# A change to a kernel

A Trainium2 kernel in raw Bass. Each change is traced through the code before it is run; then its result is given, and at the end why.

## The inputs

From the reference program:

~~~python
kernel_name = 'mk_gnn_resnorm_d2_gnn_r64_92fd05'
~~~

The reference program's inputs, by name, type and shape:

~~~text
x: float32 [100000, 64]
src: int32 [50000]
dst: int32 [50000]
edge_weight: float32 [50000]
L0_gnn_W1: float32 [64, 64]
L0_gnn_W2: float32 [64, 64]
L0_gnn_b1: float32 [1, 64]
L0_gnn_b2: float32 [1, 64]
L1_gnn_W1p: float32 [64, 64]
L1_gnn_b1p: float32 [64]
L1_gnn_W2p: float32 [64, 64]
L1_gnn_b2p: float32 [64]
L1_gnn_W1u: float32 [128, 64]
L1_gnn_b1u: float32 [64]
L1_gnn_W2u: float32 [64, 64]
L1_gnn_b2u: float32 [64]
~~~

## The kernel

This version passes the check below. Parts that the changes do not touch are left out, as marked.

~~~python
import numpy as np
import concourse.bass as bass
from concourse import mybir
from contextlib import ExitStack
F32 = mybir.dt.float32
I32 = mybir.dt.int32
ALU = mybir.AluOpType
ACT = mybir.ActivationFunctionType
AX_X = mybir.AxisListType.X
P = 128
D = 64
WT = 4
G = 8
R = WT + G
CR = P * G
GH = G // 2
M8 = D + 1
PAD = 640
ZR = 32
JOIN = 4
L2_EPS = 1e-12
LN_EPS = 1e-5
SLOPE = 0.2
RSQRT_SEED = 0x5F3759DF
def wait(eng, sem, n):
    if n > 0:
        eng.wait_ge(sem, n)
def lies(count, i, ring):
    return len(range(i, count, ring))
def gnn_kernel(nc, x, src, dst, edge_weight, w1a, w2a, b1a, b2a, w1p, b1p, w2p, b2p, w1u, b1u, w2u, b2u, out):
    N = x.shape[0]
    E = src.shape[0]
    EC = E // P
    ER = E - EC * P
    NWIN = -(-E // (WT * P))
    TILES = NWIN * WT
    assert EC < TILES
    NCH = -(-N // CR)
    TAIL = N - (NCH - 1) * CR
    TG = next(g for g in range(G, 0, -1) if TAIL % g == 0 and TAIL // g <= P)
    TP = TAIL // TG
    STEPS = max(NWIN, NCH)
    EARLY = 28 * WT
    BEFORE_SCATTER = 3
    SPAN = ((1, 2, 3, 4), tuple(b % JOIN + 1 for b in range(WT)))
    JW = sum(SPAN[1])
    table = nc.dram_tensor("table", (3 * N + PAD, D), F32, kind="Internal").ap()
    state = nc.dram_tensor("state", (2 * N + PAD, D), F32, kind="Internal").ap()
    joins = nc.dram_tensor("joins", (NWIN, JW, P, P), F32, kind="Internal").ap()
    table_rows = table[0:3 * N, :].rearrange("(n a) f -> n (a f)", a=3)
    state_rows = state[0:2 * N, :].rearrange("(n a) f -> n a f", a=2)
    def chunk(rows, c):
        at = c * CR
        p, g = (TP, TG) if c == NCH - 1 else (P, G)
        return rows[at:at + p * g], p, g
    def clearing():
        at = 0
        while at < N:
            left = min(N - at, P * ZR)
            p = next(p for p in range(P, 0, -1) if left % p == 0 and left // p <= ZR)
            yield at, p, left // p
            at += left
    ctx = ExitStack()
    with ctx:
        def sb(name, shape, dt=F32, c=ctx):
            return c.enter_context(nc.sbuf_tensor(name, shape, dt))
        def pb(name, c, banks=1):
            return c.enter_context(nc.psum_tensor(name, [P, 512] if banks == 1 else [P, banks, 512], F32))
        def sem(name, c=ctx):
            return c.enter_context(nc.semaphore(name))
# ... lines 71 to 99 left out
        def first_edges():
            c = ExitStack()
            with c:
                XR, TR, MR = 4, 4, 3
# ... lines 104 to 112 left out
                earlier = sb("earlier", [P, WT * P], F32, c)
# ... lines 114 to 127 left out
                COARSE = EARLY // WT // 4 * 4
                RING = 12
                def arrival(k):
                    if k < COARSE:
                        return k // 4, 16 * WT * 4
                    pair = (k - COARSE) // 2
                    of = min(2, NWIN - COARSE - 2 * pair)
                    return COARSE // 4 + pair % RING, 16 * WT * (2 * (pair // RING) + of)
# ... lines 136 to 147 left out
                def block_of(n, k, b):
                    at = sum(SPAN[n][0:b])
                    return weigh[n][k % 2][:, at * P:(at + SPAN[n][b]) * P]
                with nc.Block(no_gpsimd_drain=True) as block:
                    @block.sync
                    def _(sp):
                        def load_x(c):
                            of, p, g = chunk(x, c)
                            wait(sp, centred, c - XR + 1)
                            wait(sp, copied, c - XR + 1)
                            sp.dma_start(xin[c % XR][0:p, 0:g, :], of.rearrange("(g p) f -> p g f", g=g)).then_inc(x_in[c % XR], 16)
                        def store_rows(c):
                            to, p, g = chunk(table_rows[:, D:3 * D], c)
                            sp.wait_ge(centred, c + 1)
                            sp.wait_ge(copied, c + 1)
                            sp.dma_start(to.rearrange("(g p) f -> p g f", g=g),
                                         rows2[c % TR][0:p, 0:g, :, :].rearrange("p g a f -> p g (a f)")).then_inc(built[c % TR], 16)
                        def clear(rows, at, p, g, done):
                            sp.dma_start(rows[at:at + p * g, :].rearrange("(p g) f -> p g f", g=g), zeros[0:p, 0:g, :]).then_inc(done, 16)
                        sp.wait_ge(prepared, 1)
                        sp.dma_start(node[0][:, 0:EC], src[0:EC * P].rearrange("(p t) -> p t", p=P)).then_inc(loaded, 16)
                        if ER:
                            sp.dma_start(node[0][0:ER, EC:EC + 1], src[EC * P:E].rearrange("(p t) -> p t", t=1)).then_inc(loaded, 16)
                        for t, s in ((node[1], dst), (ew, edge_weight)):
                            sp.dma_start(t[:, 0:EC], s[0:EC * P].rearrange("(p t) -> p t", p=P)).then_inc(loaded2, 16)
                            if ER:
                                sp.dma_start(t[0:ER, EC:EC + 1], s[EC * P:E].rearrange("(p t) -> p t", t=1)).then_inc(loaded2, 16)
                        sp.wait_ge(prepared, 2)
                        pad = zeros[:, 0:PAD // P, :].rearrange("p r f -> p (r f)")
                        sp.dma_start(table[3 * N:3 * N + PAD, :].rearrange("(p r) f -> p (r f)", p=P), pad).then_inc(zeroed3, 16)
                        for c0 in range(XR):
                            load_x(c0)
                        for piece in clearing():
                            clear(table_rows[:, 0:D], *piece, zeroed3)
                        sp.dma_start(state[2 * N:2 * N + PAD, :].rearrange("(p r) f -> p (r f)", p=P), pad).then_inc(zeroed, 16)
                        sp.wait_ge(prepared, 3)
                        for to, of in weight_loads:
                            sp.dma_start(to, of).then_inc(weights_in, 16)
                        later = list(clearing())
                        for c0 in range(NCH):
                            store_rows(c0)
                            if c0 + XR < NCH:
                                load_x(c0 + XR)
                            if c0 % 3 == 2 and c0 // 3 < len(later):
                                clear(state_rows[:, 1, :], *later[c0 // 3], zeroed)
                        for piece in later[(NCH - 3) // 3 + 1:]:
                            clear(state_rows[:, 1, :], *piece, zeroed)
                        for s in range(TR):
                            sp.wait_ge(built[s], 16 * lies(NCH, s, TR))
                        sp.wait_ge(zeroed, 16 * (1 + len(later)))
                        sp.wait_ge(weights_in, 16 * len(weight_loads))
                    @block.gpsimd
                    def _(pool):
                        def gather(i):
                            pool.indirect_dma_start(out=xg[:, i, :], out_offset=None, in_=x[:, :],
                                                    in_offset=bass.IndirectOffsetOnAxis(ap=node[0][:, i:i + 1], axis=0),
                                                    ).then_inc(gathered[arrival(i // WT)[0]], 16)
                        def upto(k):
                            return min(EARLY + (TILES - EARLY) * k // (NWIN - 4), TILES)
                        def scatter(k):
                            pool.wait_ge(taken, k + 1)
                            pool.wait_ge(indexed, k + 1)
                            wait(pool, scattered, 16 * WT * k)
                            for b in range(WT):
                                i = k * WT + b
                                pool.indirect_dma_start(out=table[:, :], out_offset=bass.IndirectOffsetOnAxis(ap=sidx[0][:, i:i + 1], axis=0),
                                                        in_=ms[k % MR][:, b, :], in_offset=None, compute_op=ALU.add,
                                                        ).then_inc(scattered, 16)
                        pool.memset(ident[:, :], 0.0).then_inc(masks, 1)
                        pool.memset(earlier[:, :], 1.0).then_inc(masks, 1)
                        pool.wait_ge(masks, 2)
                        pool.affine_select(out=ident[:, :], in_=ident[:, :], compare_op=ALU.not_equal, fill=1.0, base=0,
                                           pattern=[[-1, P]], channel_multiplier=1).then_inc(masks, 1)
                        pool.affine_select(out=earlier[:, (WT - 1) * P:WT * P], in_=earlier[:, (WT - 1) * P:WT * P],
                                           compare_op=ALU.is_gt, fill=0.0, base=0, pattern=[[-1, P]], channel_multiplier=1
                                           ).then_inc(masks, 1)
                        pool.iota(trash_i[:, :], pattern=[[P, WT]], base=0, channel_multiplier=1).then_inc(masks, 1)
                        pool.wait_ge(loaded, 16 * (1 + (ER > 0)))
                        for i in range(EARLY):
                            gather(i)
                        pool.wait_ge(zeroed3, 16 * (1 + len(list(clearing()))))
                        for k in range(NWIN):
                            scatter(k)
                            for i in range(upto(k), upto(k + 1)):
                                gather(i)
                        pool.wait_ge(scattered, 16 * TILES)
                    @block.tensor
                    def _(pe):
                        def spread_rows(n, k):
                            q = turn[n, k]
                            if k >= 2:
                                pe.wait_ge(counted, turn[n, k - 2] + 1)
                            for b in range(WT):
                                i = k * WT + b
                                last = pe.transpose(rowp[n][k % 2][:, b * P:(b + 1) * P], key[n][:, i:i + 1].to_broadcast([P, P]),
                                                    ident[:, :])
                            last.then_inc(rows_up, 1)
                        def join(k):
                            pe.wait_ge(weighed, turn[0, k] + 1)
                            q, landed = arrival(k)
                            pe.wait_ge(gathered[q], landed)
                            wait(pe, taken, k - 1)
                            for a in range(WT):
                                for b in range(a, WT):
                                    last = pe.matmul(sums[k % 2][:, a * D:(a + 1) * D], block_of(0, k, b)[:, a * P:(a + 1) * P],
                                                     xg[:, k * WT + b, :], start=b == a, stop=b == WT - 1)
                            last.then_inc(summed, 1)
                        pe.wait_ge(masks, 5)
                        pe.wait_ge(padded, 2)
                        for n, k in order:
                            spread_rows(n, k)
                            if n == 0 and k >= 1:
                                join(k - 1)
                        join(NWIN - 1)
                    @block.scalar
                    def _(act):
                        def copy_x(c0):
                            act.wait_ge(x_in[c0 % XR], 16 * (c0 // XR + 1))
                            wait(act, built[c0 % TR], 16 * (c0 // TR))
                            act.activation(rows2[c0 % TR][:, :, 0, :], xin[c0 % XR][:, :, :], ACT.Copy).then_inc(copied, 1)
                        def take(k):
                            act.wait_ge(summed, k + 1)
                            wait(act, scattered, 16 * WT * (k - MR + 1))
                            act.activation(ms[k % MR][:, :, :].rearrange("p a f -> p (a f)"), sums[k % 2][:, 0:WT * D],
                                           ACT.Copy).then_inc(taken, 1)
                        def store_join(w):
                            act.wait_ge(weighed, turn[1, w] + 1)
                            act.dma_start(joins[w].rearrange("b p f -> p b f"), weigh[1][w % 2][:, :].rearrange("p (b f) -> p b f", f=P)
                                          ).then_inc(joined[w % 2], 16)
                        for n, k in order:
                            if n == 1:
                                store_join(k)
                                continue
                            if k >= 1:
                                take(k - 1)
                            if k < NCH:
                                copy_x(k)
                        take(NWIN - 1)
                        for s in range(2):
                            act.wait_ge(joined[s], 16 * lies(NWIN, s, 2))
                    @block.vector
                    def _(dve):
                        def build(c0):
                            s = c0 % TR
                            dve.wait_ge(x_in[c0 % XR], 16 * (c0 // XR + 1))
                            wait(dve, centred, c0 - 1)
                            dve.tensor_reduce(means[c0 % 2][:, :], xin[c0 % XR][:, :, :], AX_X, ALU.add).then_inc(meaned, 1)
                            wait(dve, built[s], 16 * (c0 // TR))
                            dve.wait_ge(meaned, c0 + 1)
                            dve.scalar_tensor_tensor(
                                out=rows2[s][:, :, 1, :], in0=means[c0 % 2][:, :].rearrange("p (g o) -> p g o", o=1).to_broadcast([P, G, D]),
                                scalar=-1.0 / D, in1=xin[c0 % XR][:, :, :], op0=ALU.mult, op1=ALU.add).then_inc(centred, 1)
                        def equal_rows(n, k):
                            q = turn[n, k]
# ... lines 302 to 319 left out
                        def scatter_rows(k):
                            at = slice(k * WT, (k + 1) * WT)
                            dve.wait_ge(counted, turn[0, k] + 1)
                            dve.scalar_tensor_tensor(out=shift[0][:, at], in0=before[0][:, at], scalar=0.0, in1=shift[0][:, at],
                                                     op0=ALU.is_equal, op1=ALU.mult).then_inc(gated, 1)
                            dve.wait_ge(gated, k + 1)
                            dve.tensor_tensor(sidx[0][:, at], shift[0][:, at], trash[0][:, :], ALU.add).then_inc(indexed, 1)
                        def per_tile(t):
                            return t[:, :].rearrange("p (k b) -> p k b", b=WT)
# ... lines 329 to 342 left out
                        for h in range(2):
# ... lines 344 to 347 left out
                            dve.memset(cenz[r, D:M8], D ** -0.5)
                        dve.wait_ge(loaded, 16 * (1 + (ER > 0)))
                        dve.wait_ge(loaded2, 32 * (1 + (ER > 0)))
                        dve.wait_ge(keyed, 2)
# ... lines 352 to 371 left out
                        dve.scalar_tensor_tensor(out=shift[1][:, :], in0=before[1][:, :], scalar=0.0, in1=shift[1][:, :],
                                                 op0=ALU.is_equal, op1=ALU.mult).then_inc(indexed1, 1)
                        dve.wait_ge(indexed1, 1)
                        dve.tensor_tensor(per_tile(sidx[1]), per_tile(shift[1]),
                                          trash[1][:, :].rearrange("p (o b) -> p o b", o=1).to_broadcast([P, NWIN, WT]),
                                          ALU.add).then_inc(indexed1, 1)
        def second_edges():
            c = ExitStack()
            with c:
                SB, SY, SW, SM = 6, 4, 3, 3
                LEAD = SB + 2
# ... lines 383 to 405 left out
                HALVES = WT // JOIN
# ... lines 407 to 413 left out
                ROUNDS = NWIN + 6
                SPARE = R // 2 * M8
                def wide(t):
                    return t.rearrange("p (g o) -> p g o", o=1).to_broadcast([P, R, D])
                def banks(t, width):
                    return t[:, :, 0:R // 2 * M8].rearrange("p b (g f) -> p b g f", g=R // 2)[:, :, :, 0:width]
                def halves(t):
                    return t.rearrange("p (b g) f -> p b g f", b=2)
                with nc.Block(no_gpsimd_drain=True) as block:
                    @block.sync
                    def _(sp):
                        def load(i):
                            s = i % SB
                            wait(sp, added, i - SB + 1)
                            rows, p, g = chunk(table_rows, i)
                            sp.dma_start(box[s][0:p, WT:WT + g, :, :].rearrange("p g a f -> p g (a f)"),
                                         rows.rearrange("(g p) f -> p g f", g=g)).then_inc(loaded[s], 16)
                        def load_join(i):
                            wait(sp, summed, i - SW + 1)
                            sp.dma_start(weigh[i % SW][:, :].rearrange("p (b f) -> p b f", f=P), joins[i].rearrange("b p f -> p b f")).then_inc(joined[i % SW], 16)
                        def store(i):
                            sp.wait_ge(normed, i + 1)
                            rows, p, g = chunk(state_rows[:, 0, :], i)
                            sp.dma_start(rows.rearrange("(g p) f -> p g f", g=g), y[i % SY][0:p, WT:WT + g, :]
                                         ).then_inc(stored[i % SY], 16)
                        for i in range(NWIN + 7):
                            if i < NWIN:
                                load(i)
                            if 0 <= i - 6 < NWIN:
                                load_join(i - 6)
                            if 0 <= i - 7 < NWIN:
                                store(i - 7)
                        for s in range(SY):
                            sp.wait_ge(stored[s], 16 * lies(NWIN, s, SY))
                    @block.gpsimd
                    def _(pool):
                        def gather(i, h):
                            if h == 0:
                                wait(pool, added, i - SB + 1)
                            for b in range(JOIN * h, JOIN * (h + 1)):
                                at = i * WT + b
                                pool.indirect_dma_start(out=box[i % SB][:, b, :, :].rearrange("p a f -> p (a f)"), out_offset=None,
                                                        in_=table_rows[:, :],
                                                        in_offset=bass.IndirectOffsetOnAxis(ap=node[1][:, at:at + 1], axis=0),
                                                        ).then_inc(gathered[i % SB], 16)
                        def scatter(k, h):
                            if h == 0:
                                pool.wait_ge(taken, k + 1)
                                wait(pool, scattered[HALVES - 1], 16 * JOIN * k)
                            else:
                                pool.wait_ge(scattered[h - 1], 16 * JOIN * (k + 1))
                            for b in range(JOIN * h, JOIN * (h + 1)):
                                at = k * WT + b
                                pool.indirect_dma_start(out=state[:, :], out_offset=bass.IndirectOffsetOnAxis(ap=sidx[1][:, at:at + 1], axis=0),
                                                        in_=ms[k % SM][:, b, :], in_offset=None, compute_op=ALU.add,
                                                        ).then_inc(scattered[h], 16)
                        for i in range(LEAD):
                            for h in range(HALVES):
                                gather(i, h)
                        for k in range(NWIN):
                            for h in range(HALVES):
                                scatter(k, h)
                                if k + LEAD < NWIN:
                                    gather(k + LEAD, h)
                        for h in range(HALVES):
                            pool.wait_ge(scattered[h], 16 * JOIN * NWIN)
                    @block.tensor
                    def _(pe):
                        def turn(i, q):
                            n = 3 * i + q
                            wait(pe, turned_in, n - 1)
                            if q == 0:
                                pe.wait_ge(multiplied, i + 1)
                            for g in range(4):
                                last = pe.transpose(turned_p[n % 2][:, g * P:(g + 1) * P],
                                                    box[i % SB][:, 4 * q + g, 0:2, :].rearrange("p a f -> p (a f)"), ident[:, :])
                            last.then_inc(turned, 1)
                        def products(i, q):
                            n = 3 * i + q
                            pe.wait_ge(turned_in, n + 1)
                            wait(pe, leaked, n - 1)
                            pe.matmul(z_p[n % 2][:, :], wz[:, :], turned_s[q][:, :], start=True, stop=True).then_inc(z_up, 1)
                        def outputs(i, b):
                            if b == 0:
                                pe.wait_ge(leaked, 3 * i + 3)
                                wait(pe, added, i)
                                wait(pe, squared, i)
                            for g in range(R // 2):
                                r = b * (R // 2) + g
                                last = pe.matmul(o_p[:, b, g * M8:(g + 1) * M8], leaky[i % 2][r // 4][:, r % 4 * P:(r % 4 + 1) * P],
                                                 cenz[:, :], start=True, stop=True)
                            last.then_inc(o_up, 1)
                        def turn_neighbours(i):
                            pe.wait_ge(normed, i + 1)
                            wait(pe, nt_in, i)
                            for q in range(2):
                                last = pe.transpose(ffn[:, q * P:(q + 1) * P], y[i % SY][:, 2 * q:2 * q + 2, :].rearrange("p a f -> p (a f)"),
                                                    ident[:, :])
                            last.then_inc(nt_up, 1)
                        def first_product(i):
                            pe.wait_ge(nt_in, i + 1)
                            wait(pe, gelu1, i)
                            pe.matmul(ffn[:, 2 * P:4 * P], wp1[:, :], nt_s[:, :], start=True, stop=True).then_inc(mixed, 1)
                        def second_product(i):
                            pe.wait_ge(gelu1, i + 1)
                            wait(pe, gelu2, i)
                            pe.matmul(ffo[:, 0:WT * D], ones[:, :], bp2[:, :], start=True, stop=False)
                            for q in range(2):
                                last = pe.matmul(ffo[:, q * P:(q + 1) * P], g1[:, q * P:(q + 1) * P], wp2[:, :],
                                                 start=False, stop=q == 1)
                            last.then_inc(mixed2, 1)
                        def join(i):
                            pe.wait_ge(joined[i % SW], 16 * (i // SW + 1))
                            pe.wait_ge(gelu2, i + 1)
                            wait(pe, taken, i)
                            for a in range(WT):
                                until = a // JOIN * JOIN + JOIN
                                for b in range(a, until):
                                    at = sum(SPAN[1][0:b]) + a % JOIN
                                    last = pe.matmul(ffo[:, (WT + a) * D:(WT + a + 1) * D], weigh[i % SW][:, at * P:(at + 1) * P],
                                                     g2[i % 2][:, b * D:(b + 1) * D], start=b == a, stop=b == until - 1)
                            last.then_inc(summed, 1)
                        def of(t, lag, what, *more):
                            if 0 <= t - lag < NWIN:
                                what(t - lag, *more)
                        for t in range(ROUNDS):
                            of(t, 2, products, 2)
                            of(t, 5, join)
                            of(t, 4, turn_neighbours)
                            of(t, 2, outputs, 0)
                            of(t, 2, outputs, 1)
                            of(t, 1, turn, 0)
                            of(t, 4, first_product)
                            of(t, 1, turn, 1)
                            of(t, 1, products, 0)
                            of(t, 1, turn, 2)
                            of(t, 1, products, 1)
                            of(t, 4, second_product)
                    @block.scalar
                    def _(act):
                        def evict(i, q):
                            act.wait_ge(turned, 3 * i + q + 1)
                            wait(act, z_up, 3 * (i - 1) + q + 1)
                            act.activation(turned_s[q][:, :], turned_p[(3 * i + q) % 2][:, :], ACT.Copy).then_inc(turned_in, 1)
                        def slope(i, q):
                            act.wait_ge(z_up, 3 * i + q + 1)
                            wait(act, o_up, 2 * (i - 1))
                            act.activation(leaky[i % 2][q][:, :], z_p[(3 * i + q) % 2][:, :], ACT.Identity, bias=bz2[:, 0:1], scale=SLOPE
                                           ).then_inc(sloped, 1)
                        def square(i):
                            act.wait_ge(o_up, 2 * (i + 1))
                            wait(act, summed_o, i)
                            act.activation(halves(sq_o[:, :, :]), banks(o_p, M8), ACT.Square).then_inc(squared, 1)
                        def square_centred(i):
                            act.wait_ge(added, i + 1)
                            wait(act, summed_y, i)
                            act.activation(sq_y[:, :, :], y[i % SY][:, :, :], ACT.Square, scale=D ** -0.5).then_inc(squared_y, 1)
                        def neighbours_in(i):
                            act.wait_ge(nt_up, i + 1)
                            wait(act, mixed, i)
                            act.activation(nt_s[:, :], ffn[:, 0:2 * P], ACT.Copy).then_inc(nt_in, 1)
                        def first_gelu(i):
                            act.wait_ge(mixed, i + 1)
                            wait(act, mixed2, i)
                            act.activation(g1[:, :], ffn[:, 2 * P:4 * P], ACT.Gelu, bias=bp1[:, 0:1]).then_inc(gelu1, 1)
                        def second_gelu(i):
                            act.wait_ge(mixed2, i + 1)
                            wait(act, summed, i - 1)
                            act.activation(g2[i % 2][:, :], ffo[:, 0:WT * D], ACT.Gelu).then_inc(gelu2, 1)
                        def take(i):
                            act.wait_ge(summed, i + 1)
                            for h in range(HALVES):
                                wait(act, scattered[h], 16 * JOIN * (i - SM + 1))
                            act.activation(ms[i % SM][:, :, :].rearrange("p a f -> p (a f)"), ffo[:, WT * D:2 * WT * D],
                                           ACT.Copy).then_inc(taken, 1)
                        def of(t, lag, what, *more):
                            if 0 <= t - lag < NWIN:
                                what(t - lag, *more)
                        act.activation(g1[:, 0:1], ident[:, 0:1], ACT.Gelu).then_inc(preset, 1)
                        act.wait_ge(preset, 1)
                        for t in range(ROUNDS):
                            of(t, 5, second_gelu)
                            of(t, 2, slope, 2)
                            of(t, 4, neighbours_in)
                            of(t, 3, square_centred)
                            of(t, 2, square)
                            of(t, 1, evict, 0)
                            of(t, 1, evict, 1)
                            of(t, 1, slope, 0)
                            of(t, 5, take)
                            of(t, 4, first_gelu)
                            of(t, 1, evict, 2)
                            of(t, 1, slope, 1)
                    @block.vector
                    def _(dve):
                        links = 0
                        def link(ins):
                            nonlocal links
                            links += 1
                            ins.then_inc(chain, 1)
                            dve.wait_ge(chain, links)
                        def multiply(i):
                            s = i % SB
                            dve.wait_ge(gathered[s], 16 * WT * (i // SB + 1))
                            dve.wait_ge(loaded[s], 16 * (i // SB + 1))
                            dve.tensor_tensor(box[s][:, :, 1, :], box[s][:, :, 1, :], box[s][:, :, 0, :], ALU.mult).then_inc(multiplied, 1)
                        def leak(i, q):
                            n = 3 * i + q
                            dve.wait_ge(sloped, n + 1)
                            dve.scalar_tensor_tensor(out=leaky[i % 2][q][:, :], in0=z_p[n % 2][:, :], scalar=bz[:, 0:1],
                                                     in1=leaky[i % 2][q][:, :], op0=ALU.add, op1=ALU.max).then_inc(leaked, 1)
                        def sum_centred(i):
                            dve.wait_ge(squared_y, i + 1)
                            dve.tensor_reduce(v2[(i + 1) % 2][:, 1, :], sq_y[:, :, :], AX_X, ALU.add).then_inc(summed_y, 1)
                        def sum_outputs(i):
                            dve.wait_ge(squared, i + 1)
                            dve.tensor_reduce(v2[i % 2][:, 0, :], sq_o[:, :, :], AX_X, ALU.add).then_inc(summed_o, 1)
                        def roots(t):
                            at = slice(0 if t - 2 < NWIN else 1, 2 if t >= 3 else 1)
                            v, r = v2[t % 2], root[t % 2]
                            if t >= 3:
                                dve.wait_ge(summed_y, t - 2)
                                dve.tensor_scalar(v[:, 1, :], v[:, 1, :], LN_EPS, None, ALU.add).then_inc(guarded, 1)
                            if t - 2 < NWIN:
                                dve.wait_ge(summed_o, t - 1)
                                dve.tensor_scalar(v[:, 0, :], v[:, 0, :], L2_EPS, None, ALU.max).then_inc(guarded, 1)
                            dve.wait_ge(guarded, min(t - 1, NWIN) + max(t - 2, 0))
                            v, r = v[:, at, :], r[:, at, :]
                            a, b, e, u = (m[:, at, :] for m in mid)
                            link(dve.tensor_scalar(r.bitcast(I32), v.bitcast(I32), -0.5, float(RSQRT_SEED), ALU.mult, ALU.add))
                            for _ in range(3):
                                link(dve.scalar_tensor_tensor(out=a, in0=r, scalar=-0.5, in1=v, op0=ALU.mult, op1=ALU.mult))
                                link(dve.tensor_tensor(b, a, r, ALU.mult))
                                link(dve.scalar_tensor_tensor(out=r, in0=b, scalar=1.5, in1=r, op0=ALU.add, op1=ALU.mult))
                            if t >= 3:
                                dve.tensor_scalar(o_p[:, 0, SPARE:SPARE + R], root[t % 2][:, 1, :], 1.0, None, ALU.mult).then_inc(spread, 1)
                        def scale(i):
                            dve.tensor_tensor(banks(o_p, D), banks(o_p, D), halves(wide(root[i % 2][:, 0, :])), ALU.mult
                                              ).then_inc(scaled, 1)
                        def add_rows(i):
                            s = i % SY
                            wait(dve, stored[s], 16 * (i // SY))
                            wait(dve, nt_up, i - SY + 1)
                            dve.wait_ge(scaled, i + 1)
                            dve.tensor_tensor(halves(y[s][:, :, :]), banks(o_p, D), halves(box[i % SB][:, :, 2, :]), ALU.add).then_inc(added, 1)
                        def normalize(i):
                            s = i % SY
                            dve.wait_ge(spread, i + 1)
                            dve.tensor_tensor(y[s][:, :, :], y[s][:, :, :], wide(o_p[:, 0, SPARE:SPARE + R]), ALU.mult).then_inc(normed, 1)
                        def of(t, lag, what, *more):
                            if 0 <= t - lag < NWIN:
                                what(t - lag, *more)
                        for t in range(ROUNDS):
                            of(t, 2, sum_outputs)
                            if 2 <= t < NWIN + 3:
                                roots(t)
                            of(t, 1, leak, 0)
                            of(t, 2, scale)
                            of(t, 3, normalize)
                            of(t, 1, leak, 1)
                            of(t, 2, add_rows)
                            of(t, 1, leak, 2)
                            of(t, 0, multiply)
                            of(t, 2, sum_centred)
        def last_rows():
            c = ExitStack()
            with c:
                SP_, SY, SV = 8, 8, 4
                pair = [sb(f"pair{s}", [P, G, 2, D], F32, c) for s in range(SP_)]
                y = [sb(f"y2_{s}", [P, G, D], F32, c) for s in range(SY)]
                small = {q: [sb(f"{q}2_{s}", [P, G], F32, c) for s in range(SV)] for q in ("ssq", "inv", "var", "rstd")}
                mhalf = sb("mhalf", [P, G], F32, c)
                sq_o = [sb(f"sq_o2_{s}", [P, G, M8], F32, c) for s in range(2)]
                sq_y = [sb(f"sq_y2_{s}", [P, G, D], F32, c) for s in range(2)]
                turned_s = [[sb(f"turned_s2_{s}_{h}", [P, GH * P], F32, c) for h in range(2)] for s in range(2)]
                hid_s = [sb(f"hid_s{s}", [P, GH * P], F32, c) for s in range(2)]
                out_s = [sb(f"out_s{s}", [P, GH * P], F32, c) for s in range(2)]
                turned_p = [pb(f"turned_p2_{h}", c) for h in range(2)]
                hid_p = pb("hid_p", c)
                out_p = pb("out_p", c)
                cen_p = [pb(f"cen_p{s}", c, 2) for s in range(2)]
                loaded = [sem(f"loaded2_{s}") for s in range(SP_)]
# ... lines 696 to 702 left out
                def wide(t):
                    return t[:, :].rearrange("p (g o) -> p g o", o=1).to_broadcast([P, G, D])
                def banks(t, width):
                    return t[:, :, 0:GH * M8].rearrange("p b (g f) -> p b g f", g=GH)[:, :, :, 0:width]
                def halves(t):
                    return t.rearrange("p (b g) f -> p b g f", b=2)
                def of(t, lag, what, *more):
                    if 0 <= t - lag < NCH:
                        what(t - lag, *more)
                with nc.Block(no_gpsimd_drain=True) as block:
                    @block.sync
                    def _(sp):
                        def load(i):
                            s = i % SP_
                            wait(sp, added, i - SP_ + 1)
                            rows, p, g = chunk(state_rows, i)
                            sp.dma_start(pair[s][0:p, 0:g, :, :].rearrange("p g a f -> p g (a f)"),
                                         rows.rearrange("(p g) a f -> p g (a f)", g=g)).then_inc(loaded[s], 16)
                        def store(i):
                            sp.wait_ge(normed, i + 1)
                            rows, p, g = chunk(out, i)
                            sp.dma_start(rows.rearrange("(p g) f -> p g f", g=g), y[i % SY][0:p, 0:g, :]).then_inc(stored[i % SY], 16)
                        for t in range(NCH + 10):
                            of(t, 0, load)
                            of(t, 10, store)
                        for s in range(SY):
                            sp.wait_ge(stored[s], 16 * lies(NCH, s, SY))
                    @block.gpsimd
                    def _(pool):
                        def inverse_norm(i):
                            pool.wait_ge(guarded_o, i + 1)
                            wait(pool, scaled, i - SV + 1)
                            pool.tensor_tensor(small["inv"][i % SV][:, :], small["ssq"][i % SV][:, :], mhalf[:, :], ALU.pow
                                               ).then_inc(inv_in, 1)
                        def inverse_deviation(i):
                            pool.wait_ge(guarded_y, i + 1)
                            wait(pool, normed, i - SV + 1)
                            pool.tensor_tensor(small["rstd"][i % SV][:, :], small["var"][i % SV][:, :], mhalf[:, :], ALU.pow
                                               ).then_inc(rstd_in, 1)
                        pool.memset(mhalf[:, :], -0.5).then_inc(half_in, 1)
                        pool.wait_ge(half_in, 1)
                        for t in range(NCH + 5):
                            of(t, 5, inverse_deviation)
                            of(t, 2, inverse_norm)
                    @block.tensor
                    def _(pe):
                        def turn(i, h):
                            pe.wait_ge(loaded[i % SP_], 16 * (i // SP_ + 1))
                            wait(pe, turned_in[h], i)
                            for g in range(GH):
                                last = pe.transpose(turned_p[h][:, g * P:(g + 1) * P],
                                                    pair[i % SP_][:, 2 * g + h, :, :].rearrange("p a f -> p (a f)"), ident[:, :])
                            last.then_inc(turned[h], 1)
                        def hidden(i):
                            wait(pe, hid_in, i)
                            for h in range(2):
                                pe.wait_ge(turned_in[h], i + 1)
                                pe.matmul(hid_p[h * D:(h + 1) * D, :], wu1[:, :], turned_s[i % 2][h][:, :], start=True, stop=True
                                          ).then_inc(hid_up[h], 1)
                        def output(i):
                            pe.wait_ge(hid_in, i + 1)
                            wait(pe, out_in, i)
                            pe.matmul(out_p[:, :], wu2[:, :], hid_s[i % 2][:, :], start=True, stop=True).then_inc(out_up, 1)
                        def centre(i):
                            pe.wait_ge(out_in, i + 1)
                            wait(pe, scaled, i - 1)
                            wait(pe, squared, i - 1)
                            for g in range(GH):
                                at = g % 2 * 2 * M8
                                last = pe.matmul(cen_p[i % 2][:, g // 2, at:at + 2 * M8], out_s[i % 2][:, g * P:(g + 1) * P], cen[:, :],
                                                 start=True, stop=True)
                            last.then_inc(cen_up, 1)
                        for t in range(NCH + 5):
                            of(t, 5, centre)
                            of(t, 1, turn, 0)
                            of(t, 1, turn, 1)
                            of(t, 2, hidden)
                            of(t, 3, output)
                    @block.scalar
                    def _(act):
                        def gelu_hidden(i):
                            for h in range(2):
                                act.wait_ge(hid_up[h], i + 1)
                            wait(act, out_up, i - 1)
                            act.activation(hid_s[i % 2][:, :], hid_p[:, :], ACT.Gelu, bias=bu1[:, 0:1]).then_inc(hid_in, 1)
                        def gelu_out(i):
                            act.wait_ge(out_up, i + 1)
                            wait(act, cen_up, i - 1)
                            act.activation(out_s[i % 2][:, :], out_p[:, :], ACT.Gelu, bias=bu2[:, 0:1]).then_inc(out_in, 1)
                        def square(i):
                            act.wait_ge(cen_up, i + 1)
                            wait(act, summed_o, i - 1)
                            act.activation(halves(sq_o[i % 2][:, :, :]), banks(cen_p[i % 2], M8), ACT.Square).then_inc(squared, 1)
                        def square_centred(i):
                            act.wait_ge(added, i + 1)
                            wait(act, summed_y, i - 1)
                            act.activation(sq_y[i % 2][:, :, :], y[i % SY][:, :, :], ACT.Square, scale=D ** -0.5).then_inc(squared_y, 1)
                        def evict(i, h):
                            act.wait_ge(turned[h], i + 1)
                            wait(act, hid_up[h], i - 1)
                            act.activation(turned_s[i % 2][h][:, :], turned_p[h][:, :], ACT.Copy).then_inc(turned_in[h], 1)
                        act.activation(hid_s[0][:, 0:1], ident[:, 0:1], ACT.Gelu).then_inc(preset, 1)
                        act.wait_ge(preset, 1)
                        for t in range(NCH + 6):
                            of(t, 3, gelu_out)
                            of(t, 4, square)
                            of(t, 6, square_centred)
                            of(t, 0, evict, 0)
                            of(t, 0, evict, 1)
                            of(t, 1, gelu_hidden)
                    @block.vector
                    def _(dve):
                        def sum_outputs(i):
                            dve.wait_ge(squared, i + 1)
                            wait(dve, inv_in, i - SV + 1)
                            dve.tensor_reduce(small["ssq"][i % SV][:, :], sq_o[i % 2][:, :, :], AX_X, ALU.add).then_inc(summed_o, 1)
                        def guard_outputs(i):
                            ssq = small["ssq"][i % SV]
                            dve.wait_ge(summed_o, i + 1)
                            dve.tensor_scalar(ssq[:, :], ssq[:, :], L2_EPS, None, ALU.max).then_inc(guarded_o, 1)
                        def scale(i):
                            s = i % SY
                            dve.wait_ge(inv_in, i + 1)
                            dve.wait_ge(cen_up, i + 1)
                            wait(dve, stored[s], 16 * (i // SY))
                            dve.tensor_tensor(halves(y[s][:, :, :]), banks(cen_p[i % 2], D), halves(wide(small["inv"][i % SV])),
                                              ALU.mult).then_inc(scaled, 1)
                        def add_rows(i):
                            s = i % SY
                            dve.wait_ge(scaled, i + 1)
                            dve.wait_ge(loaded[i % SP_], 16 * (i // SP_ + 1))
                            dve.wait_ge(turned[1], i + 1)
                            dve.tensor_tensor(y[s][:, :, :], y[s][:, :, :], pair[i % SP_][:, :, 0, :], ALU.add).then_inc(added, 1)
                        def sum_centred(i):
                            dve.wait_ge(squared_y, i + 1)
                            wait(dve, rstd_in, i - SV + 1)
                            dve.tensor_reduce(small["var"][i % SV][:, :], sq_y[i % 2][:, :, :], AX_X, ALU.add).then_inc(summed_y, 1)
                        def guard_variance(i):
                            var = small["var"][i % SV]
                            dve.wait_ge(summed_y, i + 1)
                            dve.tensor_scalar(var[:, :], var[:, :], LN_EPS, None, ALU.add).then_inc(guarded_y, 1)
                        def normalize(i):
                            s = i % SY
                            dve.wait_ge(rstd_in, i + 1)
                            dve.wait_ge(squared_y, i + 1)
                            dve.tensor_tensor(y[s][:, :, :], y[s][:, :, :], wide(small["rstd"][i % SV]), ALU.mult).then_inc(normed, 1)
                        for t in range(NCH + 8):
                            of(t, 6, sum_centred)
                            of(t, 5, add_rows)
                            of(t, 6, guard_variance)
                            of(t, 8, normalize)
                            of(t, 3, sum_outputs)
                            of(t, 4, scale)
                            of(t, 3, guard_outputs)
# ... lines 857 to 859 left out
_INS = ['x', 'src', 'dst', 'edge_weight', 'L0_gnn_W1', 'L0_gnn_W2', 'L0_gnn_b1', 'L0_gnn_b2', 'L1_gnn_W1p', 'L1_gnn_b1p',
        'L1_gnn_W2p', 'L1_gnn_b2p', 'L1_gnn_W1u', 'L1_gnn_b1u', 'L1_gnn_W2u', 'L1_gnn_b2u']
def kernel(**inputs):
# ... lines 863 to 868 left out
    for name in _INS:
        a = _np.ascontiguousarray(inputs[name])
        arrays[f"in_{name}"] = a
        args.append(nc.dram_tensor(f"in_{name}", a.shape, _mybir.dt.from_np(a.dtype), kind="ExternalInput").ap())
    args.append(nc.dram_tensor("out_0", arrays["in_x"].shape, _mybir.dt.float32, kind="ExternalOutput").ap())
# ... lines 874 to 877 left out
~~~

## The check

Each version is built for the chip and then run in the instruction-level simulator with its race detector on. The run must end, and the outputs must be finite and agree with the reference within bounds. A version can fail by a data race, a semaphore race, a deadlock, NaN or inf, wrong values, a read of memory that it has not written, or a refusal by the build. The simulator fills memory that was never written with NaN and refuses most reads of bytes that still belong to an earlier tile.

## Change 1, to the kernel above

~~~diff
--- before.py
+++ after.py
@@ -481,16 +481,18 @@
                     def _(pe):
                         def turn(i, q):
                             n = 3 * i + q
-                            wait(pe, turned_in, n - 1)
+                            wait(pe, multiplied, n - 1)
                             if q == 0:
-                                pe.wait_ge(multiplied, i + 1)
+                                s = i % SB
+                                pe.wait_ge(gathered[s], 16 * WT * (i // SB + 1))
+                                pe.wait_ge(loaded[s], 16 * (i // SB + 1))
                             for g in range(4):
                                 last = pe.transpose(turned_p[n % 2][:, g * P:(g + 1) * P],
                                                     box[i % SB][:, 4 * q + g, 0:2, :].rearrange("p a f -> p (a f)"), ident[:, :])
                             last.then_inc(turned, 1)
                         def products(i, q):
                             n = 3 * i + q
-                            pe.wait_ge(turned_in, n + 1)
+                            pe.wait_ge(multiplied, n + 1)
                             wait(pe, leaked, n - 1)
                             pe.matmul(z_p[n % 2][:, :], wz[:, :], turned_s[q][:, :], start=True, stop=True).then_inc(z_up, 1)
                         def outputs(i, b):
@@ -537,24 +539,24 @@
                             if 0 <= t - lag < NWIN:
                                 what(t - lag, *more)
                         for t in range(ROUNDS):
-                            of(t, 2, products, 2)
+                            of(t, 1, products, 0)
                             of(t, 5, join)
-                            of(t, 4, turn_neighbours)
-                            of(t, 2, outputs, 0)
-                            of(t, 2, outputs, 1)
-                            of(t, 1, turn, 0)
+                            of(t, 1, turn, 2)
                             of(t, 4, first_product)
-                            of(t, 1, turn, 1)
-                            of(t, 1, products, 0)
-                            of(t, 1, turn, 2)
                             of(t, 1, products, 1)
+                            of(t, 0, turn, 0)
+                            of(t, 1, products, 2)
+                            of(t, 3, turn_neighbours)
+                            of(t, 0, turn, 1)
                             of(t, 4, second_product)
+                            of(t, 1, outputs, 0)
+                            of(t, 1, outputs, 1)
                     @block.scalar
                     def _(act):
                         def evict(i, q):
                             act.wait_ge(turned, 3 * i + q + 1)
                             wait(act, z_up, 3 * (i - 1) + q + 1)
-                            act.activation(turned_s[q][:, :], turned_p[(3 * i + q) % 2][:, :], ACT.Copy).then_inc(turned_in, 1)
+                            act.activation(turned_s[q][0:D, :], turned_p[(3 * i + q) % 2][0:D, :], ACT.Copy).then_inc(turned_in, 1)
                         def slope(i, q):
                             act.wait_ge(z_up, 3 * i + q + 1)
                             wait(act, o_up, 2 * (i - 1))
@@ -592,18 +594,18 @@
                         act.activation(g1[:, 0:1], ident[:, 0:1], ACT.Gelu).then_inc(preset, 1)
                         act.wait_ge(preset, 1)
                         for t in range(ROUNDS):
-                            of(t, 5, second_gelu)
-                            of(t, 2, slope, 2)
-                            of(t, 4, neighbours_in)
-                            of(t, 3, square_centred)
+                            of(t, 1, evict, 1)
                             of(t, 2, square)
-                            of(t, 1, evict, 0)
-                            of(t, 1, evict, 1)
                             of(t, 1, slope, 0)
                             of(t, 5, take)
-                            of(t, 4, first_gelu)
                             of(t, 1, evict, 2)
                             of(t, 1, slope, 1)
+                            of(t, 1, slope, 2)
+                            of(t, 4, first_gelu)
+                            of(t, 2, square_centred)
+                            of(t, 0, evict, 0)
+                            of(t, 4, second_gelu)
+                            of(t, 3, neighbours_in)
                     @block.vector
                     def _(dve):
                         links = 0
@@ -612,11 +614,11 @@
                             links += 1
                             ins.then_inc(chain, 1)
                             dve.wait_ge(chain, links)
-                        def multiply(i):
-                            s = i % SB
-                            dve.wait_ge(gathered[s], 16 * WT * (i // SB + 1))
-                            dve.wait_ge(loaded[s], 16 * (i // SB + 1))
-                            dve.tensor_tensor(box[s][:, :, 1, :], box[s][:, :, 1, :], box[s][:, :, 0, :], ALU.mult).then_inc(multiplied, 1)
+                        def multiply(i, q):
+                            n = 3 * i + q
+                            dve.wait_ge(turned_in, n + 1)
+                            dve.tensor_tensor(turned_s[q][D:2 * D, :], turned_p[n % 2][D:2 * D, :], turned_s[q][0:D, :], ALU.mult
+                                              ).then_inc(multiplied, 1)
                         def leak(i, q):
                             n = 3 * i + q
                             dve.wait_ge(sloped, n + 1)
@@ -664,17 +666,19 @@
                             if 0 <= t - lag < NWIN:
                                 what(t - lag, *more)
                         for t in range(ROUNDS):
+                            of(t, 3, sum_centred)
+                            of(t, 1, multiply, 0)
+                            of(t, 1, multiply, 1)
                             of(t, 2, sum_outputs)
+                            of(t, 1, leak, 0)
                             if 2 <= t < NWIN + 3:
                                 roots(t)
-                            of(t, 1, leak, 0)
+                            of(t, 1, multiply, 2)
                             of(t, 2, scale)
                             of(t, 3, normalize)
                             of(t, 1, leak, 1)
                             of(t, 2, add_rows)
                             of(t, 1, leak, 2)
-                            of(t, 0, multiply)
-                            of(t, 2, sum_centred)
         def last_rows():
             c = ExitStack()
             with c:
~~~

### Trace

1. The diff, hunk by hunk, all in `second_edges`.
 - PE `turn`: the wait on `turned_in` becomes `multiplied` at n - 1; for q == 0 the waits on `gathered[s]` and `loaded[s]` replace `multiplied` at i + 1. It reads `box` and writes `turned_p[n % 2]`.
 - PE `products`: waits on `multiplied` at n + 1 instead of `turned_in`.
 - PE loop: new order; `turn 0/1` move to lag 0, `products 2` and `outputs` to lag 1, `turn_neighbours` to lag 3.
 - ACT `evict`: copies only partitions 0:D.
 - ACT loop: new order and lags.
 - DVE `multiply(i, q)`: now PSUM rows D:2D times `turned_s[q][0:D]`, into `turned_s[q][D:2D]`.
 - DVE loop: new order; `sum_centred` at lag 3, three multiplies at lag 1.

2. Does the product stay the same mathematically? `turn` transposes `box[..., 0:2, :]` flattened to 128 columns, so partitions 0:64 hold column-a 0 transposed and 64:128 hold a 1 transposed. Formerly a 1 was multiplied by a 0 beforehand. Now row 64+f is a1 times row f, a0. The values agree. Is `box[...,1,:]` used elsewhere? `add_rows` reads only index 2. This closes.

3. Are the new operands legal? Output partitions 64..127, in0 PSUM partitions 64..127, in1 SBUF partitions 0..63. One tensor input is in PSUM, one in SBUF. The Trainium skill's VectorE page restricts two SBUF inputs that start in different quadrants; here only one is in SBUF, so `is_A` is false. One PSUM input is within the limit of the PSUM page. Shapes are [64, 512] each; 64 partitions starting at 64 stay inside 128. Legal by what is stated.

4. PE waits in `turn`. `wait(pe, multiplied, n - 1)` for n = 3i+q: multiplied >= n-1 means multiplies 0..n-2 are done, and n-2 is the last user of `turned_p[n % 2]`. Evict n-2 also read it; multiply n-2 waited for `turned_in` >= n-1, so evict n-2 is complete and covered transitively. ACT and DVE on one bank: evict n reads partitions 0:64, multiply n reads 64:128 after evict n. Evict n+1 uses the other bank. No bank conflict.

5. Box reuse: `added` for i - SB + 1 gates the reload of the slot. `turn(i, 2)` must precede it. Chain: add_rows(i) waits `scaled`, scale(i) follows roots, which follow summed_o, squared, o_up(i), leaked(3i+3), z_up, multiplied, turned(3i+3). So `added` i+1 implies the turns of box i are done. `add_rows` reads box index 2 and formerly DVE saw `loaded` in `multiply`; now only PE waits, and DVE learns it through turned, turned_in and the chain. Box index 2 is written by gathers and loads, both waited on by PE before turn. Ordered transitively.

6. `turned_s[q]` reuse. Evict(i,q) waits z_up >= 3(i-1)+q+1, so product (i-1,q) has read all of it, and that product waited for multiply (i-1,q), which is the reader of rows 0:D. Then multiply(i,q) writes rows D:2D after evict(i,q). Closed.

7. `z_p[n % 2]`: products n waits leaked >= n-1, so leak n-2 is done; slope n-2 precedes it. Closed. `leaky[i % 2][q]`: slope waits o_up >= 2(i-1), meaning outputs i-2 complete. Closed.

8. `o_p`: outputs(i, 0) waits added >= i and squared >= i. It now runs at PE round i+1. Also SPARE in `o_p[:, 0, SPARE:SPARE+R]` is bank 0, columns 390 to 401. `roots(t)` writes it for t >= 3 and `normalize(t-3)` reads it. Who orders outputs(i) against these DVE accesses to bank 0? Formerly outputs(i) ran at PE round i+2 after `turn_neighbours(i-2)`, lag 4, which waits `normed` >= i-1. Now at PE round t, outputs(t-1) follows `turn_neighbours(t-3)`, which waits normed >= t-2. So with i = t-1, normed >= i-1 again: normalize(i-2) complete. Next spread write is for index i-1, made by roots(i+2), and normalize(i-1) in DVE round i+2. In that round roots(i+2) first waits summed_o >= i+1, which needs squared(i), which needs o_up >= 2(i+1): outputs(i) done. So the spread write of bank 0 occurs after outputs(i). For outputs(i+1): it follows normed >= i. Closed except at the tail, where no outputs remain. The ACT square(i) against DVE spread and normalize: square(i) is complete before summed_o i+1. But is ACT square(i+1) gated by o_up of i+1: closed.

9. `roots` summed_y: with t >= 3, waits summed_y >= t-2, i.e. sum_centred(t-3). New order places `of(t, 3, sum_centred)` at the start of round t, before roots(t). Good. v2 slot: sum_centred(i) writes `v2[(i+1) % 2][:, 1]` at round i+3, and roots(i+3) reads `v2[(i+3) % 2]`, the same slot. Previous roots of that slot, t-2, ended via `link` waits. `guarded` totals are unchanged; the old order issued sum_centred earlier, so only later now. The v slot 0: sum_outputs(t-2) writes `v2[t % 2][:,0]`, and the last reader is roots(t-2). Closed.

10. Other hidden orderings. `square_centred(i)` reads `y[i % SY]` after added(i) at ACT round i+2, and normalize(i) writes y at DVE round i+3 after roots(i+3) waits summed_y. Closed. sq_y: square_centred(i) waits summed_y >= i. `sq_o` waits summed_o >= i. `turn_neighbours(i)` at PE round i+3 waits normed i+1, which DVE reaches in round i+3. `ffn` columns 0:256 and 256:512 share one bank: `turn_neighbours` writes bank ffn while ACT `first_gelu(i-1)` may read 256:512? PE round t: order is first_product(t-4), turn_neighbours(t-3), second_product(t-4). turn_neighbours(t-3) is now issued after first_product(t-4), waiting only normed >= t-2 and nt_in >= t-3. ACT first_gelu(t-4) reads `ffn[:, 2P:4P]` after mixed >= t-3. Is there any wait in PE between first_product(t-4) and turn_neighbours(t-3) on gelu1 >= t-3? Between them are products 1, turn 0, products 2, all on round t-1 items. Formerly turn_neighbours(i) ran with nothing of i-1 open: second_product(i-1), waiting gelu1 >= i, came at the end of the previous round.

11. Test whether other waits order first_gelu(t-4) before turn_neighbours(t-3). ACT round t order: evict 1, square(t-2), slope 0, take, evict 2, slope 1, slope 2, first_gelu(t-4), square_centred(t-2), evict(t,0), second_gelu, neighbours_in(t-3). PE's products(t-1,2) waits multiplied for n=3(t-1)+2, needing evict(t-1,2), before first_gelu; and leaked >= n-1, needing slope(t-1,0). turn(t,0), n=3t, needs multiplied >= 3t-1, i.e. multiply (t-1,1). Normed >= t-2 needs normalize(t-3) in DVE round t, requiring summed_y(t-3), from square_centred(t-3), ACT round t-1. None needs first_gelu(t-4) of ACT round t.

12. What precedes normalize(t-3) in DVE round t: sum_centred, multiply 0 and 1, sum_outputs(t-2), leak(t-1,0), roots, multiply 2, scale. leak 0 needs slope(t-1,0); multiply 2 needs evict(t-1,2). All are ahead of slope 1 and slope 2 on ACT. The slope(t-1,2) just before `first_gelu` waits z_up for products(t-1,2), which PE issues two lines ahead of `turn_neighbours`. So both start from the same event with no increment between them.

13. Middle trip, t = 10. PE issues first_product(6), products(9,1), turn(10,0), products(9,2), then turn_neighbours(7), with waits normed >= 8 and nt_in >= 7. nt_in >= 7 is neighbours_in(6), ACT round 9. normed >= 8 is normalize(7). gelu1 >= 7 (first_gelu(6)) is waited on only by second_product(6), two lines later. Meanwhile ACT, after slope(9,2), reads `ffn[:, 2P:4P]` of window 6. `ffn` has 512 columns in use, addressed as a two-dimensional tile, one 2 KiB bank. PE writes columns 0:256 and ACT reads 256:512 across all 128 partitions. The bytes are disjoint, but the PSUM page of the Trainium skill states that any two engines on one bank and quadrant at once collide, disjoint columns included.

14. Was it closed before? Old PE round t had turn_neighbours(t-4) early, after second_product(t-5) of the round before, which waited gelu1 >= t-4. The new order puts second_product(t-4) after turn_neighbours(t-3). First possible meeting is t = 4: first_gelu(0) against turn_neighbours(1). t = 3 has no gelu.

15. `ffo`, the sister bank: second_product(t-4) waits gelu1 from first_gelu(t-4), which follows take(t-5) on ACT, and join waits gelu2. Ordered by completion.

16. Deadlock: in round t, PE needs multiplies of window t-1, which need evicts at lag 1; evict(t,0) needs only turn(t,0), which waits multiply(t-1,1). square_centred(t-2) waits add_rows(t-2), behind leak 1 and so slope 1, already issued. second_gelu(t-4) waits second_product, behind turn(t,1), needing multiply(t-1,2). outputs(t-1) closes on leak 2 and add_rows(t-2). The last lag, 5, fits ROUNDS = NWIN + 6. No cycle.

17. Weighing: data values, buffer reuse and progress all hold. The remaining fault is the `ffn` bank, shared without order by turn_neighbours(t-3) and first_gelu(t-4). Lesser doubt: the mixed partition bases in `multiply`. The `ffn` declaration is among the omitted lines, yet its 4P columns fill one bank exactly. The forecast is a PSUM bank conflict.

Verdict before the run: it fails with a data race (chance of passing: 27 in 100).

### Result

The version failed with a data race.

~~~text
PsumBankConflict: PSUM bank conflict (core 0): PE WRITE(ffn) and the earlier Activation READ(ffn) both use PSUM bank 6, partitions 0-31, and nothing orders them: the earlier instruction is Activation instruction #326 and engine PE is only synchronized with Activation instructions through #323.
Prior Instruction I-19369 : ACT Activation wait:S[mixed1]>=1 out=[dt.float32@g1_set:[[256, 128], [1, 256]]] in=[dt.float32@ffn_set+256:[[512, 128], [1, 256]], dt.float32@bp1_set:[[1, 128], [1, 1]], 1, 0] func=ActivationFunctionType.Gelu  update:S[gelu11]++1
Current Instruction I-12985 :  PE Matmult wait:S[nt_in1]>=1 out=[dt.float32@ffn_set:[[512, 128], [1, 128]]] in=[dt.float32@ident_set:[[128, 128], [1, 128]], dt.float32@y1_set:[[768, 128], [1, 128]]] start_tensor_calc=True stop_tensor_calc=True is_transpose=True tile_size=(128, 128) tile_position=(0, 0) 
~~~

## Trying a fix

Step 13 found this fault. In the message, Activation #326 is `first_gelu(0)`, shown by `mixed1` >= 1, and the PE write is `turn_neighbours(1)`, shown by `nt_in1` >= 1. PE's synchronization stops at #323. The write needs `gelu1` >= i first.

~~~diff
--- before.py
+++ after.py
@@ -509,4 +509,5 @@
                             pe.wait_ge(normed, i + 1)
                             wait(pe, nt_in, i)
+                            wait(pe, gelu1, i)
                             for q in range(2):
                                 last = pe.transpose(ffn[:, q * P:(q + 1) * P], y[i % SY][:, 2 * q:2 * q + 2, :].rearrange("p a f -> p (a f)"),
~~~

`gelu1` at i means that `first_gelu(i - 1)` has finished reading `ffn` before the transposes write it. The new risk is a deadlock. In round t that Gelu needs `first_product(t - 4)`, and ACT reaches it after `slope(t - 1, 2)`, which needs `products(t - 1, 2)`. PE issues both before the new wait, so no cycle forms. The recounted `o_p`, `ffo`, `turned_p` and `z_p` orders hold; left-out declarations and a hidden second fault remain the doubt. Chance of passing: 88 in 100.

The patched version passed the check.

The run confirms that waiting for `gelu1` at i closes the reported conflict and that the check finds no second fault; the patched version was not run on a chip. The patch cures the fault and keeps every line of change 1. It gives up the overlap of `turn_neighbours(i)` with `first_gelu(i - 1)`, which is the forbidden one, and PE's later instructions queue behind that wait.

## Why change 1 failed

The rule that decides the case is in the message: accesses by two engines to one bank and quadrant conflict when nothing orders them, even at disjoint columns; the Trainium skill's PSUM page says that two engines there at the same time collide. The page says such a collision on trn2 gives error 1004 and mostly wrong reads, so a chip is at risk whenever the two overlap (not run).

Before the change, `second_product(i - 1)` closed the previous round, and its `gelu1` wait came before `turn_neighbours(i)`.

The trace in hindsight. Steps 10 to 14 decided it, and step 14 named the exact pair. False words remain.
Step 9: "the old order issued sum_centred earlier": it was the last line of a round at lag 2 and is now the first of the next at lag 3, the same place in the DVE order.
Step 10: "all on round t-1 items": `of(t, 0, turn, 0)` handles window t.
Step 12: "both start from the same event": `turn_neighbours` waits `normed` and `nt_in`; `slope` waits `z_up`. Also "two lines ahead": in change 1's PE loop `of(t, 1, products, 2)` is the line directly before `of(t, 3, turn_neighbours)`.
Step 13: "waited on only by second_product(6)": `first_product(7)` also waits `gelu1` at 7, a round later.
Step 16: "needs only turn(t,0)": `evict(t,0)` also waits `z_up` for `products(t-1,0)`, which PE issues earlier in the round. Also "evicts at lag 1": `evict(t-1,0)`, which `multiply(t-1,0)` needs, is issued at lag 0 in ACT round t-1. The finding of no cycle stands.
Step 17's guess that `ffn` fills one bank is consistent with the message's bank 6. The doubt over mixed partition bases in `multiply` is settled for the check: the patched version keeps that instruction and passed.

To carry over. When a change reorders stages of different engines that share one PSUM bank, check that every two accesses to the same bank and 32-partition quadrant by two engines are still ordered by completion, directly or through a chain of waits. This holds for reads and writes alike, disjoint columns included.
